# Filler matmuls placed at chosen PSUM bank claims, with several bank claims moved ahead of the tensor engine's data waits

A Trainium2 kernel in raw Bass, reviewed for correctness before it was run.

## The reference

~~~python
import numpy as np
import jax
import jax.numpy as jnp
def _softmax(x, axis=-1):
    return jax.nn.softmax(x, axis=axis)
def _gelu(x):
    return jax.nn.gelu(x, approximate=True)
def _silu(x):
    return jax.nn.silu(x)
def _sigmoid(x):
    return jax.nn.sigmoid(x)
def _layernorm(x, axis=-1, eps=1e-05):
    m = jnp.mean(x, axis=axis, keepdims=True)
    v = jnp.var(x, axis=axis, keepdims=True)
    return (x - m) / jnp.sqrt(v + eps)
def _scatter_add(tgt, idx, src, axis=0):
    return tgt.at[idx].add(src)
def _segment_sum(src, seg, n):
    return jax.ops.segment_sum(src, seg, n)
kernel_name = 'mk_adaln_d1_jaxref_r8_dc744c'
def setup_inputs(seed: int=0):
    np.random.seed(seed)
    _w = jnp.asarray
    def _L0_attn_setup():
        import jax, jax.numpy as jnp
        import numpy as np
        DIM = 128
        N_HEADS = 16
        HEAD_DIM = DIM // N_HEADS
        D_LATENT = 32
        B, T = (1, 512)
        key = jax.random.key(seed)
        ks = jax.random.split(key, 6)
        s = 0.02
        return {'x': jax.random.normal(ks[0], (B, T, DIM), dtype=jnp.float32), 'W_DKV': jax.random.normal(ks[1], (DIM, D_LATENT), dtype=jnp.float32) * s, 'W_UK': jax.random.normal(ks[2], (D_LATENT, DIM), dtype=jnp.float32) * s, 'W_UV': jax.random.normal(ks[3], (D_LATENT, DIM), dtype=jnp.float32) * s, 'W_UQ': jax.random.normal(ks[4], (DIM, DIM), dtype=jnp.float32) * s, 'W_O': jax.random.normal(ks[5], (DIM, DIM), dtype=jnp.float32) * s}
    _L0_attn_in = _L0_attn_setup()
    def _L0_ffn_setup():
        import jax, jax.numpy as jnp
        import numpy as np
        DIM = 128
        DEPTH = 2
        HEADS = 8
        DIM_HEAD = 64
        WINDOW = 64
        INNER = HEADS * DIM_HEAD
        HID = int(DIM * 4 * 2 / 3)
        B, N = (2, 1024)
        QK_SCALE = 8.0
        def shift_token(t):
            t1, t2 = jnp.split(t, 2, axis=-1)
            t2 = jnp.pad(t2, ((0, 0), (1, 0), (0, 0)))[:, :-1]
            return jnp.concatenate([t1, t2], axis=-1)
        def l2norm(t):
            return t / jnp.clip(jnp.linalg.norm(t, axis=-1, keepdims=True), 1e-12)
        def rotate_half(x):
            x1, x2 = jnp.split(x, 2, axis=-1)
            return jnp.concatenate([-x2, x1], axis=-1)
        def rotary_xpos(q, k):
            n = q.shape[-2]
            half_idx = jnp.arange(0, DIM_HEAD, 2, dtype=jnp.float32)
            inv_freq = 1.0 / 10000.0 ** (half_idx / DIM_HEAD)
            t = jnp.arange(n, dtype=jnp.float32)
            freqs = t[:, None] * inv_freq[None, :]
            freqs = jnp.concatenate([freqs, freqs], axis=-1)
            base = (half_idx + 0.4 * DIM_HEAD) / (1.4 * DIM_HEAD)
            power = (t - n // 2) / float(WINDOW // 2)
            scale = base[None, :] ** power[:, None]
            scale = jnp.concatenate([scale, scale], axis=-1)
            cos, sin = (jnp.cos(freqs), jnp.sin(freqs))
            q = q * cos * scale + rotate_half(q) * sin * scale
            k = k * cos / scale + rotate_half(k) * sin / scale
            return (q, k)
        def local_attention(q, k, v):
            b, h, n, d = q.shape
            w = n // WINDOW
            bq = q.reshape(b, h, w, WINDOW, d) * QK_SCALE
            bk = k.reshape(b, h, w, WINDOW, d)
            bv = v.reshape(b, h, w, WINDOW, d)
            def look_around(t):
                p = jnp.pad(t, ((0, 0), (0, 0), (1, 0), (0, 0), (0, 0)))
                return jnp.concatenate([p[:, :, :w], p[:, :, 1:]], axis=3)
            bk, bv = (look_around(bk), look_around(bv))
            bt = jnp.arange(n).reshape(w, WINDOW)
            btp = jnp.pad(bt, ((1, 0), (0, 0)), constant_values=-1)
            btk = jnp.concatenate([btp[:w], btp[1:]], axis=1)
            sim = jnp.einsum('bhwid,bhwjd->bhwij', bq, bk)
            i = bt[:, :, None]
            j = btk[:, None, :]
            mask = (i < j) | (i > j + WINDOW) | (j == -1)
            sim = jnp.where(mask, -jnp.finfo(sim.dtype).max, sim)
            attn = jax.nn.softmax(sim, axis=-1)
            out = jnp.einsum('bhwij,bhwjd->bhwid', attn, bv)
            return out.reshape(b, h, n, d)
        def _layer(x, wqkv, qs, ksc, wo, lg, lb, w1, b1, w2, b2):
            b, n, _ = x.shape
            h = shift_token(x)
            qkv = h @ wqkv
            q, k, v = jnp.split(qkv, 3, axis=-1)
            to_heads = lambda t: t.reshape(b, n, HEADS, DIM_HEAD).transpose(0, 2, 1, 3)
            q, k, v = (to_heads(q), to_heads(k), to_heads(v))
            q = l2norm(q) * qs
            k = l2norm(k) * ksc
            q, k = rotary_xpos(q, k)
            o = local_attention(q, k, v)
            o = o.transpose(0, 2, 1, 3).reshape(b, n, INNER)
            x = x + o @ wo
            h = shift_token(x)
            mu = h.mean(-1, keepdims=True)
            var = h.var(-1, keepdims=True)
            h = (h - mu) / jnp.sqrt(var + 1e-05) * lg + lb
            h = h @ w1 + b1
            a, g = jnp.split(h, 2, axis=-1)
            h = a * jax.nn.gelu(g, approximate=False)
            x = x + h @ w2 + b2
            return x
        key = jax.random.key(seed)
        ks = jax.random.split(key, 6)
        return {'x': jax.random.normal(ks[0], (B, N, DIM), jnp.float32), 'wqkv': jax.random.normal(ks[1], (DEPTH, DIM, 3 * INNER), jnp.float32) * 0.02, 'q_scale': jnp.ones((DEPTH, DIM_HEAD), jnp.float32), 'k_scale': jnp.ones((DEPTH, DIM_HEAD), jnp.float32), 'wo': jax.random.normal(ks[2], (DEPTH, INNER, DIM), jnp.float32) * 0.02, 'ln_g': jnp.ones((DEPTH, DIM), jnp.float32), 'ln_b': jnp.zeros((DEPTH, DIM), jnp.float32), 'w1': jax.random.normal(ks[3], (DEPTH, DIM, 2 * HID), jnp.float32) * 0.02, 'b1': jnp.zeros((DEPTH, 2 * HID), jnp.float32), 'w2': jax.random.normal(ks[4], (DEPTH, HID, DIM), jnp.float32) * 0.02, 'b2': jnp.zeros((DEPTH, DIM), jnp.float32)}
    _L0_ffn_in = _L0_ffn_setup()
    _L0_c = _w((lambda *s: np.random.randn(*s).astype(np.float32) * 0.05)(16, 128))
    _L0_wmod = _w((lambda *s: np.random.randn(*s).astype(np.float32) * 0.05)(128, 6 * 128) * 128 ** (-0.5))
    _d = {'L0_attn_x': _L0_attn_in['x'], 'L0_attn_W_DKV': _L0_attn_in['W_DKV'], 'L0_attn_W_UK': _L0_attn_in['W_UK'], 'L0_attn_W_UV': _L0_attn_in['W_UV'], 'L0_attn_W_UQ': _L0_attn_in['W_UQ'], 'L0_attn_W_O': _L0_attn_in['W_O'], 'L0_ffn_wqkv': _L0_ffn_in['wqkv'], 'L0_ffn_q_scale': _L0_ffn_in['q_scale'], 'L0_ffn_k_scale': _L0_ffn_in['k_scale'], 'L0_ffn_wo': _L0_ffn_in['wo'], 'L0_ffn_ln_g': _L0_ffn_in['ln_g'], 'L0_ffn_ln_b': _L0_ffn_in['ln_b'], 'L0_ffn_w1': _L0_ffn_in['w1'], 'L0_ffn_b1': _L0_ffn_in['b1'], 'L0_ffn_w2': _L0_ffn_in['w2'], 'L0_ffn_b2': _L0_ffn_in['b2'], 'L0_c': _L0_c, 'L0_wmod': _L0_wmod}
    _x0 = _d['L0_attn_x']
    _d['L0_attn_x'] = jax.random.normal(jax.random.fold_in(jax.random.key(seed), 1), (16, 512, 128), dtype=_x0.dtype)
    del _x0
    return _d
def reference(L0_attn_x, L0_attn_W_DKV, L0_attn_W_UK, L0_attn_W_UV, L0_attn_W_UQ, L0_attn_W_O, L0_ffn_wqkv, L0_ffn_q_scale, L0_ffn_k_scale, L0_ffn_wo, L0_ffn_ln_g, L0_ffn_ln_b, L0_ffn_w1, L0_ffn_b1, L0_ffn_w2, L0_ffn_b2, L0_c, L0_wmod):
    def _L0_attn_ref(x, W_DKV, W_UK, W_UV, W_UQ, W_O):
        import jax, jax.numpy as jnp
        import numpy as np
        DIM = 128
        N_HEADS = 16
        HEAD_DIM = DIM // N_HEADS
        D_LATENT = 32
        B, T = (1, 512)
        b, t, d = x.shape
        h, hd = (N_HEADS, HEAD_DIM)
        c_kv = x @ W_DKV
        k = (c_kv @ W_UK).reshape(b, t, h, hd)
        v = (c_kv @ W_UV).reshape(b, t, h, hd)
        q = (x @ W_UQ).reshape(b, t, h, hd)
        scale = 1.0 / jnp.sqrt(jnp.asarray(hd, x.dtype))
        scores = jnp.einsum('bqhd,bkhd->bhqk', q, k) * scale
        causal = jnp.tril(jnp.ones((t, t), dtype=bool))
        scores = jnp.where(causal, scores, jnp.asarray(-jnp.inf, scores.dtype))
        probs = jax.nn.softmax(scores, axis=-1)
        ctx = jnp.einsum('bhqk,bkhd->bqhd', probs, v).reshape(b, t, d)
        return ctx @ W_O
    def _L0_ffn_ref(x, wqkv, q_scale, k_scale, wo, ln_g, ln_b, w1, b1, w2, b2):
        import jax, jax.numpy as jnp
        import numpy as np
        DIM = 128
        DEPTH = 2
        HEADS = 8
        DIM_HEAD = 64
        WINDOW = 64
        INNER = HEADS * DIM_HEAD
        HID = int(DIM * 4 * 2 / 3)
        B, N = (2, 1024)
        QK_SCALE = 8.0
        def shift_token(t):
            t1, t2 = jnp.split(t, 2, axis=-1)
            t2 = jnp.pad(t2, ((0, 0), (1, 0), (0, 0)))[:, :-1]
            return jnp.concatenate([t1, t2], axis=-1)
        def l2norm(t):
            return t / jnp.clip(jnp.linalg.norm(t, axis=-1, keepdims=True), 1e-12)
        def rotate_half(x):
            x1, x2 = jnp.split(x, 2, axis=-1)
            return jnp.concatenate([-x2, x1], axis=-1)
        def rotary_xpos(q, k):
            n = q.shape[-2]
            half_idx = jnp.arange(0, DIM_HEAD, 2, dtype=jnp.float32)
            inv_freq = 1.0 / 10000.0 ** (half_idx / DIM_HEAD)
            t = jnp.arange(n, dtype=jnp.float32)
            freqs = t[:, None] * inv_freq[None, :]
            freqs = jnp.concatenate([freqs, freqs], axis=-1)
            base = (half_idx + 0.4 * DIM_HEAD) / (1.4 * DIM_HEAD)
            power = (t - n // 2) / float(WINDOW // 2)
            scale = base[None, :] ** power[:, None]
            scale = jnp.concatenate([scale, scale], axis=-1)
            cos, sin = (jnp.cos(freqs), jnp.sin(freqs))
            q = q * cos * scale + rotate_half(q) * sin * scale
            k = k * cos / scale + rotate_half(k) * sin / scale
            return (q, k)
        def local_attention(q, k, v):
            b, h, n, d = q.shape
            w = n // WINDOW
            bq = q.reshape(b, h, w, WINDOW, d) * QK_SCALE
            bk = k.reshape(b, h, w, WINDOW, d)
            bv = v.reshape(b, h, w, WINDOW, d)
            def look_around(t):
                p = jnp.pad(t, ((0, 0), (0, 0), (1, 0), (0, 0), (0, 0)))
                return jnp.concatenate([p[:, :, :w], p[:, :, 1:]], axis=3)
            bk, bv = (look_around(bk), look_around(bv))
            bt = jnp.arange(n).reshape(w, WINDOW)
            btp = jnp.pad(bt, ((1, 0), (0, 0)), constant_values=-1)
            btk = jnp.concatenate([btp[:w], btp[1:]], axis=1)
            sim = jnp.einsum('bhwid,bhwjd->bhwij', bq, bk)
            i = bt[:, :, None]
            j = btk[:, None, :]
            mask = (i < j) | (i > j + WINDOW) | (j == -1)
            sim = jnp.where(mask, -jnp.finfo(sim.dtype).max, sim)
            attn = jax.nn.softmax(sim, axis=-1)
            out = jnp.einsum('bhwij,bhwjd->bhwid', attn, bv)
            return out.reshape(b, h, n, d)
        def _layer(x, wqkv, qs, ksc, wo, lg, lb, w1, b1, w2, b2):
            b, n, _ = x.shape
            h = shift_token(x)
            qkv = h @ wqkv
            q, k, v = jnp.split(qkv, 3, axis=-1)
            to_heads = lambda t: t.reshape(b, n, HEADS, DIM_HEAD).transpose(0, 2, 1, 3)
            q, k, v = (to_heads(q), to_heads(k), to_heads(v))
            q = l2norm(q) * qs
            k = l2norm(k) * ksc
            q, k = rotary_xpos(q, k)
            o = local_attention(q, k, v)
            o = o.transpose(0, 2, 1, 3).reshape(b, n, INNER)
            x = x + o @ wo
            h = shift_token(x)
            mu = h.mean(-1, keepdims=True)
            var = h.var(-1, keepdims=True)
            h = (h - mu) / jnp.sqrt(var + 1e-05) * lg + lb
            h = h @ w1 + b1
            a, g = jnp.split(h, 2, axis=-1)
            h = a * jax.nn.gelu(g, approximate=False)
            x = x + h @ w2 + b2
            return x
        for l in range(DEPTH):
            x = _layer(x, wqkv[l], q_scale[l], k_scale[l], wo[l], ln_g[l], ln_b[l], w1[l], b1[l], w2[l], b2[l])
        return x
    x = L0_attn_x
    mod = (_silu(L0_c) @ L0_wmod).reshape(L0_c.shape[0], 6, 1, -1)
    sa, ca, ga, sb, cb, gb = (mod[:, 0], mod[:, 1], mod[:, 2], mod[:, 3], mod[:, 4], mod[:, 5])
    ga = (2 * (ga >= 0) - 1) * jnp.maximum(jnp.abs(ga), 0.25)
    gb = (2 * (gb >= 0) - 1) * jnp.maximum(jnp.abs(gb), 0.25)
    h = _layernorm(x, axis=-1) * (1 + ca) + sa
    x = x + ga * _L0_attn_ref(h, L0_attn_W_DKV, L0_attn_W_UK, L0_attn_W_UV, L0_attn_W_UQ, L0_attn_W_O)
    h = _layernorm(x, axis=-1) * (1 + cb) + sb
    x = x + gb * _L0_ffn_ref(h, L0_ffn_wqkv, L0_ffn_q_scale, L0_ffn_k_scale, L0_ffn_wo, L0_ffn_ln_g, L0_ffn_ln_b, L0_ffn_w1, L0_ffn_b1, L0_ffn_w2, L0_ffn_b2)
    return x
_drawn_inputs = setup_inputs
def setup_inputs(seed=0):
    import zlib
    import numpy as np
    out = dict(_drawn_inputs(seed))
    spreads = {'L0_ffn_q_scale': (1.0, 0.6),
     'L0_ffn_k_scale': (1.0, 0.6),
     'L0_ffn_ln_g': (1.0, 0.6),
     'L0_ffn_ln_b': (0.0, 0.8),
     'L0_ffn_b1': (0.0, 0.8),
     'L0_ffn_b2': (0.0, 0.78)}
    factors = {'L0_attn_W_DKV': 8.0,
     'L0_attn_W_UK': 8.0,
     'L0_attn_W_UV': 8.0,
     'L0_attn_W_UQ': 8.0,
     'L0_attn_W_O': 8.0,
     'L0_ffn_wqkv': 7.653,
     'L0_ffn_wo': 7.653,
     'L0_ffn_w1': 8.0,
     'L0_ffn_w2': 8.0}
    for name, (base, spread) in spreads.items():
        noise = np.random.default_rng([zlib.crc32(name.encode()), seed]).standard_normal(out[name].shape)
        drawn = base * np.exp(spread * noise) if base else spread * noise
        out[name] = jnp.asarray(drawn.astype(out[name].dtype))
    for name, factor in factors.items():
        out[name] = (out[name] * factor).astype(out[name].dtype)
    return out
~~~

## The kernel before

This version passed the check below.

Parts that the change does not touch are left out, as marked.

~~~python
from contextlib import ExitStack
import concourse.bass as bass
import numpy as np
from concourse import mybir
F32 = mybir.dt.float32
BF16 = mybir.dt.bfloat16
ALU = mybir.AluOpType
ACT = mybir.ActivationFunctionType
AX_X = mybir.AxisListType.X
P = 128
T = 512
NT = T // P
B = 16
H1, D1 = 16, 8
R1 = H1 // 2
G1 = H1 // 4
SLOTS = 7
EDGE = D1 * SLOTS
H2, D2 = 8, 64
NP2 = H2 // 2
HID = 341
CH = [(0, 128), (128, 128), (256, 85)]
DEPTH = 2
EPS = 1e-5
EXP_AND_LN = "natural_log_exp_and_others"
GELU = "gelu_and_others"
MASKED = -1e37
SC1 = float(D1) ** -0.5
QK_SCALE = 8.0
NORM_SCALE = 2.0 ** 20
MAX_INVERSE = 1e12
S2 = 2
BANKS = 8
HALF = P // 2
MAX_UNITS = [[(0, 0, 0), (2, 0, P)], [(3, 0, 0)], [(1, 0, 0), (1, 1, 2 * P)], [(0, 1, 0), (2, 1, P)], [(3, 1, 0)]]
SCORE_UNITS = [[(0, 0, 0)], [(0, 1, 0)], [(1, 0, 0), (3, 0, 3 * P)], [(1, 1, 0), (3, 1, 3 * P)], [(2, 0, 0), (2, 1, 2 * P)]]
UNITS = len(MAX_UNITS)
OFF = [0, 512, 1024, 896]
Q_PART = [0, 1, 2, 0, 1, 0, 1]
K_PART = [1, 2, 0, 2, 0, 0, 1]
SPREADS = 16 * 2 * 2 * SLOTS
SHIFTS = {("scale", 1): 0, ("wout", 0): 1, ("down", 0): 2, ("wout", 1): 3}
def steps():
    units = [[("max", g, i) for i in range(UNITS)] for g in range(G1)] + [[], []]
    out = [("keep",), ("values",)] + units[0] + [("rows1", 0)] + units[1] + [("rows1", 1)]
# ... lines 46 to 70 left out
PLACES = {
# ... lines 72 to 98 left out
TURNS = {
# ... lines 100 to 117 left out
}
def merged(engine):
    names = [steps()[i] for i in PLACES[engine]]
    rest = [iter([(b, name) for k in range(B // S2 + 1) for back, name in names for b in [s + S2 * (k - back)] if 0 <= b < B])
# ... lines 122 to 129 left out
ORDER = {engine: merged(engine) for engine in PLACES}
FIRST_BANKS = ("012300131042043604634603420630434062402640264204624062360426624062423222232646726041722674072460642036304324"
# ... lines 132 to 137 left out
               "602640367435465254565042425624014502146172054106123243012030346352031020410671716402674507275204727024064026"
               "016423060270246470246452034620626046706026042701475405654505246465064234526340316254320367647236272747016203"
               "202632453534620456274070420747240260246236045262472406072406014250642646206726246204723071021610121406061260"
               "450146502536410542567607456474702716475464054235352046230143631640363460420462452067424634602034602016470264"
               "262402342462406345031041210141602021420670162704752610764723203672636303452647646276017170264012630434064303"
               "604624602672401626036042436042450614206202642362602640367435465254565042425624014502146172054106123243012030"
               "346352031020410671716402674507275204727024064026016423060270246470246452034620626046706026042701475405654505"
               "246465064234526340316254320367647236272747016203202632453534620456274070420747240260246236045262472406072406"
               "014250642646206726246204723071021610121406061260450146502536410542567607456474702716475464054235352046230143"
               "631640363460420462452067424634602034602016470264262402342462406345031041210141602021420670162704752610764723"
               "203672636303452647646276017170264012630434064303604624602672401626036042436042450614206202642362602640367435"
               "465254565042425624014502146172054106123243012030346352031020410671716402674507275204727024064026016423060270"
               "246470246452034620626046706026042701475405654505246465064234526340316254320367647236272747016203202632453534"
               "620456274070420747240260246236045262472406072406014250642646206726246204723071021610121406062601450645121465"
               "102332130122054246401010520110510510410140512010234206677601000626454245015010000001540222")
class Sem:
    def __init__(self, each, per):
        self.each, self.per = each, per
    def __getitem__(self, s):
        return self.each[s]
    def at(self, b, count):
        return self.each[b % S2], self.per * (b // S2) + count
class Banks:
    def __init__(self, ps, full):
        self.ps, self.full = ps, full
        self.n, self.last, self.used = [0] * BANKS, [[] for _ in range(BANKS)], {}
        self.firsts = iter(FIRST_BANKS)
    def view(self, k, count):
        return self.ps[:, k, :] if count == 1 else self.ps[:, k:k + 2, :].rearrange("p a n -> p (a n)")
    def take(self, pe, key, readers, count=1):
        k = int(next(self.firsts))
        for sem, value in dict.fromkeys(self.last[k] + self.last[k + count - 1]):
            pe.wait_ge(sem, value)
        self.last[k:k + count] = [readers] * count
        self.n[k] += 1
        self.used[key] = (k, self.n[k], count)
        return self.view(k, count), self.full[k]
    def wait(self, eng, key):
        k, n, count = self.used[key]
        eng.wait_ge(self.full[k], n)
        return self.view(k, count)
def build(nc, x, wdkv, wuk, wuv, wuq, wo1, wqkv, q_scale, k_scale, wo, ln_g, ln_b, w1, b1, w2, b2,
          cond, wmod, c_f32, c_bits, c_rot, c_edge, out):
    with ExitStack() as ctx:
        def sb(name, shape, dt=F32):
            return ctx.enter_context(nc.sbuf_tensor(name, shape, dt))
        def sem(name):
            return ctx.enter_context(nc.semaphore(name))
        def sems(name):
            return [sem(f"{name}{s}") for s in range(S2)]
        cf = sb("cf", [P, 3, P])
        ident, centre, mean = cf[:, 0, :], cf[:, 1, :], cf[:, 2, :]
        cb = sb("cb", [P, 6 * P + T], BF16)
# ... lines 191 to 213 left out
        Q = [sb(f"Q{s}", [P, NP2 * T]) for s in range(S2)]
# ... lines 215 to 218 left out
        V = [sb(f"V{s}", [P, NT * H2 * D2]) for s in range(S2)]
# ... lines 220 to 244 left out
        VB = [a[:, 4 * T:4 * T + NT * H2 * D2].rearrange("p (t h d) -> p t h d", t=NT, d=D2) for a in flat]
        turned = 4 * T + NT * H2 * D2
        PT = [a[:, turned:turned + 3 * T].rearrange("p (i n) -> p i n", n=T) for a in flat]
# ... lines 248 to 254 left out
        ps = ctx.enter_context(nc.psum_tensor("ps", [P, BANKS, T], F32))
# ... lines 256 to 296 left out
        vb_r = Sem(sems("vb_r"), 16 * 2 * DEPTH)
        wm_r = Sem(sems("wm_r"), 8)
        wb_r = Sem(sems("wb_r"), 8)
        we_r = Sem(sems("we_r"), 16)
        pt_r = Sem(sems("pt_r"), 16)
        share_r = Sem(sems("share_r"), 16)
        part_r = Sem(sems("part_r"), 16)
        c2_r = Sem(sems("c2_r"), 8)
        hres_r = Sem(sems("hres_r"), 4)
        ge_r = Sem(sems("ge_r"), 6)
        hid_r = Sem(sems("hid_r"), 6)
        fin_r = Sem(sems("fin_r"), 1)
        on_r = Sem(sems("on_r"), 1)
        stored = Sem(sems("stored"), 16)
        banks = Banks(ps, full)
        edge = c_edge.bitcast(BF16).rearrange("p (h n) -> p h n", n=T)
        x_v = x.rearrange("b (t p) c -> b p t c", p=P)
        out_v = out.rearrange("b (t p) c -> b p t c", p=P)
        prep = flat[1]
        dkv = prep[:, 0:32]
        uk = prep[0:32, 32:160]
        uv = prep[0:32, 160:288]
        dkvT = prep[0:32, 288:416]
        wq_raw = prep[:, 416:544]
        cnat = prep[0:B, 544:672]
        cT, ce, cr, csil = (prep[:, 672 + i * B:672 + (i + 1) * B] for i in range(4))
        wm = prep[:, 736:736 + 6 * P]
        scl = prep[:, 1504:1504 + DEPTH * 2 * D2].rearrange("p (l j d) -> p l j d", l=DEPTH, j=2)
        rot_raw = prep[:, 1760:1760 + NT * 4 * D2].rearrange("p (t j d) -> p t j d", t=NT, j=4)
        LATE = 6 + 4 * DEPTH + 2 + 3 * DEPTH + 1
        gab = vec[:, 0:2 * B].rearrange("p (j b) -> p j b", j=2)
        gsg = vec[:, 2 * B:4 * B].rearrange("p (j b) -> p j b", j=2)
        lgb = vec[:, 4 * B:4 * B + 2 * DEPTH].rearrange("p (l j) -> p l j", j=2)
        with nc.Block() as block:
            @block.tensor
            def _(pe):
                def transposes(dst, src):
                    for t in range(NT):
                        mm = pe.transpose(dst[:, t * P:(t + 1) * P], src(t), ident)
                    return mm
                def masked(bank, blocks, causal, left, right, rows, products):
                    quads = [(half, r) for half in range(2) for r in range(2)]
                    for half, r in quads:
# ... lines 340 to 355 left out
                def step(b, kind, *a):
                    s = b % S2
                    if kind == "load":
                        bank, full = banks.take(pe, (b, "xT"), [xt_r.at(b, 1)])
                        pe.wait_ge(*x_in.at(b, 16))
                        if b == 0:
                            pe.wait_ge(ld_const, 16)
                            pe.wait_ge(zeroed, BANKS // 2)
                            pe.wait_ge(filled, 2 + 2 * S2)
                        transposes(bank, lambda t: xn[s][:, t, :]).then_inc(full, 1)
                        if b == 0:
                            bank, full = banks.take(pe, "narrow", [(prep_act, 3)])
                            pe.wait_ge(ld_kv, 16 * 4)
                            pe.wait_ge(ld_cond, 16 * 2)
                            pe.transpose(bank[0:32, 0:P], dkv, ident)
                            pe.transpose(bank[:, P:P + B], cnat, ident[0:B, 0:B]).then_inc(full, 1)
                    elif kind == "center":
                        n, = a
                        if n == 0:
                            pe.wait_ge(*xt_r.at(b, 1))
                        elif n == 1:
                            pe.wait_ge(*x1_r.at(b, 1))
                        else:
                            pe.wait_ge(*hsa_r.at(b, 2 * (n - 2) + 2))
                            pe.wait_ge(*hsp_r.at(b, 2 * (n - 2) + 2))
                        bank, full = banks.take(pe, (b, "xc", n), [sq_r[n].at(b, max(n, 1))] + [y_r[n].at(b, 1)] * (n < 2))
                        src = xT1 if n == 0 else (xT if n == 1 else hs)[s][:, :]
                        pe.matmul(bank, centre, src, start=True, stop=True).then_inc(full, 1)
                        if b == 0 and n == 0:
                            bank, full = banks.take(pe, "factors", [(prep_act, 5), (prep_dve, 5)], 2)
                            pe.wait_ge(prep_act, 1)
                            pe.matmul(bank[:, 0:P], dkvT, uk, start=True, stop=True)
                            pe.matmul(bank[:, P:2 * P], dkvT, uv, start=True, stop=True)
                            pe.wait_ge(prep_dve, 4)
                            for j in range(6):
                                mm = pe.matmul(bank[:, T + j * B:T + (j + 1) * B], wm[:, j * P:(j + 1) * P], csil, start=True, stop=True)
                            mm.then_inc(full, 1)
                    elif kind == "spread":
                        n, = a
                        bank, full = banks.take(pe, (b, "var", n), [rs_r[n].at(b, 2 * max(n, 1) - 1)])
                        pe.wait_ge(*sq_r[n].at(b, max(n, 1)))
                        pe.matmul(bank, mean, (sq[s] if n else sq1), start=True, stop=True).then_inc(full, 1)
                        if b == 0 and n == 0:
                            bank, full = banks.take(pe, "added", [(prep_act, 6)])
# ... lines 400 to 404 left out
                    elif kind == "proj":
                        i, = a
                        pe.wait_ge(*y_r[0].at(b, 1))
                        bank, full = banks.take(pe, (b, "qk", i), [hi_r.at(b, i + 1), res_r.at(b, i + 1)])
                        pe.matmul(bank, (Wq, Wk)[i][:, :], y1, start=True, stop=True).then_inc(full, 1)
                    elif kind == "values":
                        bank, full = banks.take(pe, (b, "v"), [v1_r.at(b, 1)])
# ... lines 412 to 470 left out
                        bank, full = banks.take(pe, (b, "turn", g), [cn_r.at(b, g + 1)])
                        pe.wait_ge(*cg_r.at(b, g + 1))
                        transposes(bank, lambda t: cg[s][:, g, t * P:(t + 1) * P]).then_inc(full, 1)
                    elif kind == "join":
                        bank, full = banks.take(pe, (b, "join"), [ct_r.at(b, 1)])
                        pe.wait_ge(*cn_r.at(b, 4))
                        transposes(bank, lambda t: cn[s][:, t, :]).then_inc(full, 1)
                    elif kind == "out":
                        bank, full = banks.take(pe, (b, "out"), [x1_r.at(b, 1)])
                        pe.wait_ge(*ct_r.at(b, 1))
                        if b < S2:
                            pe.wait_ge(ld_late, 16 * LATE)
                        pe.matmul(bank, Wo1[:, :], y[s][:, :], start=True, stop=True).then_inc(full, 1)
                    elif kind == "qkv":
                        l, t = a
                        if t == 0:
                            pe.wait_ge(*hsa_r.at(b, 2 * l + 1))
                            pe.wait_ge(*hsp_r.at(b, 2 * l + 1))
                        n = NT * l + t + 1
                        lhs = hs[s][:, t * P:(t + 1) * P]
                        bank, full = banks.take(pe, (b, "qkv", l, t), [t_r.at(b, 3 * n)], 2)
                        pe.matmul(bank[:, 0:T], lhs, Wqkv[:, l, 0:T], start=True, stop=True)
                        pe.matmul(bank[:, T:2 * T], lhs, Wqkv[:, l, T:2 * T], start=True, stop=True).then_inc(full, 1)
                    elif kind == "v":
                        l, t = a
                        n = NT * l + t + 1
                        lhs = hs[s][:, t * P:(t + 1) * P]
                        if t == 0:
                            pe.wait_ge(*hsa_r.at(b, 2 * l + 1))
                            pe.wait_ge(*hsp_r.at(b, 2 * l + 1))
                        bank, full = banks.take(pe, (b, "v2", l, t), [v2_r.at(b, n)])
                        pe.matmul(bank, lhs, Wqkv[:, l, 2 * T:3 * T], start=True, stop=True).then_inc(full, 1)
                    elif kind in ("qheads", "kheads"):
                        l, t = a
                        n = NT * l + t + 1
                        if kind == "qheads":
                            pe.wait_ge(*sum_r.at(b, n))
                            bank, full = banks.take(pe, (b, "qT", l, t), [qt_r.at(b, n)])
                            src = t1[s][t % 3][:, 0:T]
                        else:
                            pe.wait_ge(*rot_r.at(b, n))
                            bank, full = banks.take(pe, (b, "kT", l, t), [kt_r.at(b, n)])
                            src = t1[s][t % 3][:, T:2 * T]
                        transposes(bank, lambda p: src[:, p * P:(p + 1) * P]).then_inc(full, 1)
                    elif kind == "wscore":
                        l, p = a
                        n = NP2 * l + p
                        bank, full = banks.take(pe, (b, "wscore", l, p), [we_r.at(b, 2 * n + 2)], 2)
                        if p == 0:
                            pe.wait_ge(*qt_r.at(b, NT * (l + 1)))
                            pe.wait_ge(*kt_r.at(b, NT * (l + 1)))
                        for half in range(2):
                            for r in range(2):
                                rows = slice(D2 * r, D2 * r + D2)
                                pe.matmul(bank[D2 * half:D2 * half + D2, r * T:(r + 1) * T], identb[rows, rows],
                                          band_q[half][rows, :], start=True, stop=False, skip_group_check=True)
                        for t in range(NT):
# ... lines 528 to 531 left out
                                    k0 = max(q0 - D2, 0)
                                    wd = q0 + D2 - k0
                                    mm = pe.matmul(bank[D2 * half:D2 * half + D2, r * T + (t + 1) * P - wd:r * T + (t + 1) * P],
                                                   Q2[s][rows, p, q0:q0 + D2], K2[s][rows, p, k0:k0 + wd],
                                                   start=False, stop=True, skip_group_check=True)
                        mm.then_inc(full, 1)
                    elif kind == "pturn":
                        l, p, r = a
                        n = NP2 * l + p
                        bank, full = banks.take(pe, (b, "pturn", l, p, r), [pt_r.at(b, 2 * n + r + 1)])
                        pe.wait_ge(*part_r.at(b, 2 * n + r + 1))
                        transposes(bank, lambda t: P2[s][2 * (p % 3) + r][:, t * P:(t + 1) * P]).then_inc(full, 1)
                    elif kind == "wctx":
                        l, p = a
                        n = NP2 * l + p
                        if p == 0:
                            pe.wait_ge(*v2_r.at(b, NT * (l + 1)))
                            pe.wait_ge(*vb_r.at(b, 16 * 2 * (l + 1)))
                        bank, full = banks.take(pe, (b, "pv", l, p), [c2_r.at(b, n + 1)])
                        pe.wait_ge(*pt_r.at(b, 2 * n + 2))
                        for t in range(NT):
                            for half, val in enumerate((VB, V2)):
                                q0 = t * P + half * D2
                                for r in range(2):
                                    mm = pe.matmul(bank[D2 * r:D2 * r + D2, q0:q0 + D2], val[s][:, t, 2 * p + r, :],
                                                   PT[s][:, (2 * n + r) % 3, q0:q0 + D2], start=True, stop=True,
                                                   skip_group_check=True)
                        mm.then_inc(full, 1)
                    elif kind == "wout":
                        l, = a
                        bank, full = banks.take(pe, (b, "wout", l), [hres_r.at(b, 2 * l + 1)])
                        pe.wait_ge(*c2_r.at(b, NP2 * (l + 1)))
                        for p in range(NP2):
                            mm = pe.matmul(bank, Wo[:, l, p, :], ctx2[s][:, p, :], start=(p == 0), stop=(p == NP2 - 1))
                        mm.then_inc(full, 1)
                    elif kind == "hid":
                        l, c = a
                        c0, cn_ = CH[c]
                        n = 3 * l + c + 1
                        if c == 0:
                            pe.wait_ge(*y_r[l + 2].at(b, l + 2))
                            if b < S2:
                                pe.wait_ge(prep_act, 10)
                        bank, full = banks.take(pe, (b, "gate", l, c), [ge_r.at(b, n)])
                        pe.matmul(bank[0:cn_, :], W1[:, l, HID + c0:HID + c0 + cn_], y[s][:, :],
                                  start=True, stop=True).then_inc(full, 1)
                        bank, full = banks.take(pe, (b, "hid", l, c), [hid_r.at(b, n)])
                        pe.matmul(bank[0:cn_, :], W1[:, l, c0:c0 + cn_], y[s][:, :], start=True, stop=True).then_inc(full, 1)
                    elif kind == "down":
                        l, = a
                        bank, full = banks.take(pe, (b, "down", l), [hres_r.at(b, 2 * l + 2)])
                        for c, (c0, cn_) in enumerate(CH):
                            pe.wait_ge(*hid_r.at(b, 3 * l + c + 1))
                            mm = pe.matmul(bank, W2[0:cn_, l, c, :], hid[s][0:cn_, c, :], start=(c == 0), stop=(c == 2))
                        mm.then_inc(full, 1)
                    elif kind == "final":
                        bank, full = banks.take(pe, (b, "final"), [on_r.at(b, 1)])
                        pe.wait_ge(*fin_r.at(b, 1))
                        transposes(bank, lambda t: xT[s][:, t * P:(t + 1) * P]).then_inc(full, 1)
                for b, name in ORDER["PE"]:
                    step(b, *name)
            @block.scalar
            def _(act):
                def step(b, kind, *a):
                    s = b % S2
                    if kind == "load":
                        if b:
                            act.wait_ge(*keep_r.at(b - 1, 1))
                            act.wait_ge(*sq_r[0].at(b - 1, 1))
                        act.activation(xT1, banks.wait(act, (b, "xT")), ACT.Copy).then_inc(xt_r[s], 1)
                        if b == 0:
# ... lines 603 to 607 left out
                    elif kind == "center":
                        n, = a
                        bank = banks.wait(act, (b, "xc", n))
                        if n == 0 and b:
                            act.wait_ge(*spread_r.at(b - 1, SPREADS))
                        act.activation((sq[s] if n else sq1), bank, ACT.Square).then_inc(sq_r[n][s], 1)
                        if b == 0 and n == 0:
                            bank = banks.wait(act, "factors")
# ... lines 616 to 618 left out
                    elif kind == "spread":
                        n, = a
                        dst = (rs[s] if n else rs1)
                        act.activation(dst, banks.wait(act, (b, "var", n)), ACT.Ln, bias=eps[:, 0:1]).then_inc(rs_r[n][s], 1)
                        act.wait_ge(*rs_r[n].at(b, 2 * max(n, 1) - 1))
                        act.activation(dst, dst, ACT.Exp, scale=-0.5).then_inc(rs_r[n][s], 1)
                        if b == 0 and n == 0:
# ... lines 626 to 633 left out
                    elif kind == "values":
                        if b >= S2:
                            act.wait_ge(*c2_r.at(b, 0))
                        src = banks.wait(act, (b, "v")).rearrange("p (t h d) -> p t h d", t=NT, h=H1)
                        for t in range(NT):
# ... lines 639 to 669 left out
                    elif kind == "qkv":
                        l, t = a
                        n = NT * l + t
                        if l or t:
                            act.wait_ge(*ss_r.at(b, n))
                        act.activation(sqk[s], banks.wait(act, (b, "qkv", l, t)), ACT.Square).then_inc(sqk_r[s], 1)
                    elif kind == "v":
                        l, t = a
                        act.activation(V2[s][:, t, :, 0:D2], banks.wait(act, (b, "v2", l, t)).rearrange("p (h d) -> p h d", d=D2),
                                       ACT.Copy).then_inc(v2_r[s], 1)
                    elif kind == "norm":
                        l, t = a
# ... lines 682 to 705 left out
                    elif kind == "wctx":
                        l, p = a
                        act.activation(ctx2[s][:, p, :], banks.wait(act, (b, "pv", l, p)), ACT.Copy).then_inc(c2_r[s], 1)
                    elif kind == "hid":
                        l, c = a
                        c0, cn_ = CH[c]
                        if c == 0:
                            act.preload_act_table_set(GELU)
                            if b < S2:
                                act.wait_ge(prep_dve, 13)
                        bank = banks.wait(act, (b, "gate", l, c))
                        if c == 2:
                            act.wait_ge(*hid_r.at(b, 3 * l + 1))
                        act.activation(gel[s][0:cn_, c % 2, :], bank[0:cn_, :], ACT.Gelu,
                                       bias=B1[0:cn_, l, 1, c:c + 1]).then_inc(ge_r[s], 1)
                        if c == 2:
                            act.preload_act_table_set(EXP_AND_LN)
                    shift = SHIFTS.get((kind, *a))
                    if shift is not None:
                        if shift == 0:
                            act.wait_ge(*y_r[1].at(b, 1))
                            act.activation(hs[s][0:D2, :], y[s][0:D2, :], ACT.Identity,
                                           bias=mod[0:D2, 3, b:b + 1]).then_inc(hsa_r[s], 1)
                        else:
                            act.wait_ge(*hres_r.at(b, shift))
                            act.activation(hs[s][0:D2, :], hT[s][0:D2, :], ACT.Copy).then_inc(hsa_r[s], 1)
                act.preload_act_table_set(EXP_AND_LN)
                for b, name in ORDER["ACT"]:
                    step(b, *name)
            @block.vector
            def _(dve):
                def split_max(b, n, k, hi, lo):
                    s = b % S2
                    dve.tensor_copy(hi, k).then_inc(nmh_r[s], 1)
                    dve.wait_ge(*nmh_r.at(b, n + 1))
                    dve.tensor_tensor(lo, k, hi, ALU.subtract).then_inc(nml_r[s], 1)
                def step(b, kind, *a):
                    s = b % S2
                    if kind == "load" and b == 0:
# ... lines 745 to 748 left out
                        dve.wait_ge(prep_act, 3)
                        dve.tensor_scalar(ce, ce, 1.0, None, ALU.add).then_inc(prep_dve, 1)
                        dve.wait_ge(prep_dve, 2)
                        dve.reciprocal(cr, ce).then_inc(prep_dve, 1)
                        dve.wait_ge(prep_dve, 3)
                        dve.tensor_tensor(csil, cT, cr, ALU.mult).then_inc(prep_dve, 1)
                    elif kind == "center" and b == 0 and a[0] == 0:
                        bank = banks.wait(dve, "factors")
                        dve.tensor_copy(mod[:, :, :].rearrange("p j b -> p (j b)"), bank[:, T:T + 6 * B]).then_inc(prep_dve, 1)
                        dve.wait_ge(prep_dve, 5)
                        dve.tensor_scalar(mod[:, 1::3, :], mod[:, 1::3, :], 1.0, None, ALU.add).then_inc(prep_dve, 1)
                    elif kind == "keep" and b == 0:
                        dve.wait_ge(ld_late, 16 * LATE)
# ... lines 762 to 770 left out
                    elif kind == "values" and b == 0:
                        gates = mod[:, 2::3, :]
                        dve.wait_ge(prep_dve, 6)
                        dve.tensor_scalar(gsg, gates, 0.0, None, ALU.is_ge).then_inc(prep_dve, 1)
                        dve.wait_ge(prep_dve, 7)
                        dve.tensor_scalar(gsg, gsg, 2.0, -1.0, ALU.mult, ALU.add).then_inc(prep_dve, 1)
                        dve.wait_ge(prep_dve, 8)
                        dve.tensor_tensor(gab, gates, gsg, ALU.mult).then_inc(prep_dve, 1)
                        dve.wait_ge(prep_dve, 9)
                        dve.tensor_scalar(gab, gab, 0.25, None, ALU.max).then_inc(prep_dve, 1)
                        dve.wait_ge(prep_dve, 10)
                        dve.tensor_tensor(gates, gab, gsg, ALU.mult).then_inc(prep_dve, 1)
# ... lines 783 to 786 left out
                        for l in range(DEPTH):
                            dve.tensor_scalar(W1[:, l, :], W1[:, l, :], lgb[:, l, 0:1], None, ALU.mult).then_inc(prep_dve, 1)
                    elif kind == "scale":
                        n, = a
                        dve.wait_ge(*rs_r[n].at(b, 2 * max(n, 1)))
                        if n < 2:
                            if b < S2:
                                dve.wait_ge(prep_dve, 6)
                            if n == 0 and b:
                                dve.wait_ge(*v1_r.at(b - 1, 1))
                                dve.wait_ge(*res_r.at(b - 1, 2))
                                dve.wait_ge(*hi_r.at(b - 1, 2))
                            dve.scalar_tensor_tensor(y[s][:, :] if n else y1, banks.wait(dve, (b, "xc", n)), mod[:, 3 * n + 1, b:b + 1],
                                                     (rs[s] if n else rs1), ALU.mult, ALU.mult).then_inc(y_r[n][s], 1)
                        else:
                            dve.tensor_tensor(y[s][:, :], hs[s][:, :], rs[s], ALU.mult).then_inc(y_r[n][s], 1)
                    elif kind == "proj":
                        i, = a
# ... lines 805 to 810 left out
                    elif kind == "max":
                        g, u = a
                        if g == 0 and u == 0 and b >= S2:
                            dve.wait_ge(*nml_r.at(b, 0))
                        src = banks.wait(dve, (b, "max", g, u)).rearrange("p (r n) -> p r n", r=2)
                        if u == 2:
                            dve.tensor_reduce(nm[s][:, 1, 4 * g:4 * g + 4].rearrange("p (i r) -> p r i", r=2),
                                              src.rearrange("p r (i n) -> p r i n", i=2), AX_X, ALU.max, negate=True).then_inc(nm_r[s], 1)
                        else:
                            for qt, i, o in MAX_UNITS[u]:
# ... lines 821 to 847 left out
                    elif kind == "rotate":
                        l, t = a
                        n = NT * l + t
                        i = t % 3
                        bank = banks.wait(dve, (b, "qkv", l, t))
                        dve.wait_ge(*sqk_r.at(b, n + 1))
                        if n == 0 and b < S2:
                            dve.wait_ge(prep_rot, 6 * DEPTH)
                        if t >= 3:
                            banks.wait(dve, (b, "qT", l, t - 3))
                            banks.wait(dve, (b, "kT", l, t - 3))
                        qk = bank.rearrange("p (j h d) -> p j h d", j=2, h=H2)
                        cos = rot[:, l, 0, t, :, :].unsqueeze(2).broadcast_to([P, 2, H2, D2])
                        dve.tensor_tensor(t1[s][i].rearrange("p (j h d) -> p j h d", j=2, h=H2), qk, cos,
                                          ALU.mult).then_inc(t_r[s], 1)
                        if n:
                            dve.wait_ge(*sum_r.at(b, n))
                        for half in range(2):
                            o, q = half * 32, (1 - half) * 32
                            sin = rot[:, l, 1, t, :, o:o + 32].unsqueeze(2).broadcast_to([P, 2, H2, 32])
                            dve.tensor_tensor(t2[s].rearrange("p (j h d) -> p j h d", j=2, h=H2)[:, :, :, o:o + 32],
                                              qk[:, :, :, q:q + 32], sin, ALU.mult).then_inc(t_r[s], 1)
                        dve.tensor_reduce(nrm[s][:, i, 0, :], sqk[s].rearrange("p (h d) -> p h d", d=D2), AX_X,
                                          ALU.add).then_inc(ss_r[s], 1)
                    elif kind == "wscore":
# ... lines 873 to 877 left out
                        dst = wm2[s][:, :, 2 * p:2 * p + 2].rearrange("p t r -> p r t")
                        dve.tensor_reduce(dst, src, AX_X, ALU.max, negate=True).then_inc(wm_r[s], 1)
                        dve.wait_ge(*wm_r.at(b, n + 1))
                        if p == 0:
# ... lines 882 to 886 left out
                    elif kind == "pturn":
                        l, p, r = a
                        n = NP2 * l + p
                        if 2 * p + r >= 3:
                            banks.wait(dve, (b, "pv", l, (2 * p + r - 3) // 2))
                        bank = banks.wait(dve, (b, "pturn", l, p, r))
                        dve.tensor_copy(PT[s][:, (2 * n + r) % 3, :], bank).then_inc(pt_r[s], 1)
# ... lines 894 to 906 left out
                    elif kind == "hid":
                        l, c = a
                        c0, cn_ = CH[c]
                        dve.wait_ge(*ge_r.at(b, 3 * l + c + 1))
                        bank = banks.wait(dve, (b, "hid", l, c))
                        dve.scalar_tensor_tensor(hid[s][0:cn_, c, :], bank[0:cn_, :], B1[0:cn_, l, 0, c:c + 1],
# ... lines 913 to 924 left out
                    if shift is not None:
                        if shift == 0:
                            dve.wait_ge(*y_r[1].at(b, 1))
                            dve.tensor_scalar(hs[s][D2:P, 1:T], y[s][D2:P, 0:T - 1], mod[D2:P, 3, b:b + 1], None,
                                              ALU.add).then_inc(hsp_r[s], 1)
                        else:
                            dve.wait_ge(*hres_r.at(b, shift))
                            dve.tensor_copy(hs[s][D2:P, 1:T], hT[s][D2:P, 0:T - 1]).then_inc(hsp_r[s], 1)
                for i in range(0, BANKS, 2):
                    dve.memset(ps[:, i:i + 2, :].rearrange("p a n -> p (a n)"), 0.0).then_inc(zeroed, 1)
                for b, name in ORDER["DVE"]:
                    step(b, *name)
            @block.gpsimd
            def _(pool):
                def step(b, kind, *a):
                    s = b % S2
                    if kind == "keep":
# ... lines 942 to 945 left out
                    elif kind == "values":
                        if b >= S2:
                            banks.wait(pool, (b - S2, "pv", DEPTH - 1, NP2 - 1))
                        pool.memset(V1[s][:, :, :, D1:16], 0.0).then_inc(vone_r[s], 1)
                        pool.wait_ge(*vone_r.at(b, 1))
# ... lines 951 to 958 left out
                    elif kind == "rotate":
                        l, t = a
                        pool.wait_ge(*t_r.at(b, 3 * (NT * l + t + 1)))
                        pool.tensor_tensor(t1[s][t % 3], t1[s][t % 3], t2[s], ALU.add).then_inc(sum_r[s], 1)
                    elif kind == "scale" and a[0] == 1:
# ... lines 964 to 1063 left out
def constants():
# ... lines 1065 to 1072 left out
    band_q = np.tile(np.where(in_band, 0.0, MASKED), (1, NT + 1))
# ... lines 1074 to 1089 left out
_INS = ["L0_attn_x", "L0_attn_W_DKV", "L0_attn_W_UK", "L0_attn_W_UV", "L0_attn_W_UQ", "L0_attn_W_O", "L0_ffn_wqkv",
        "L0_ffn_q_scale", "L0_ffn_k_scale", "L0_ffn_wo", "L0_ffn_ln_g", "L0_ffn_ln_b", "L0_ffn_w1", "L0_ffn_b1",
        "L0_ffn_w2", "L0_ffn_b2", "L0_c", "L0_wmod"]
def kernel(**inputs):
# ... lines 1094 to 1099 left out
    for name, a in given:
        arrays[f"in_{name}"] = a
        args.append(nc.dram_tensor(f"in_{name}", a.shape, mybir.dt.from_np(a.dtype), kind="ExternalInput").ap())
    out = nc.dram_tensor("out", (B, T, P), F32, kind="ExternalOutput").ap()
# ... lines 1104 to 1107 left out
~~~

## The change

The tensor engine's clock drops after idle stretches, so the change gives it throwaway work where it would otherwise wait for data. `FILLS` names bank claims by position in `FIRST_BANKS` and gives a number of dummy bf16 matmuls for each. `take` issues them into the bank just claimed, and the real product then overwrites them. In `center`, `qkv`, `v`, `qheads`, `kheads`, `wctx` and the gate part of `hid`, the claim moves ahead of the operand waits so that the fillers run during the wait.

~~~diff
--- before.py
+++ after.py
@@ -149,8 +149,14 @@
                "465254565042425624014502146172054106123243012030346352031020410671716402674507275204727024064026016423060270"
                "246470246452034620626046706026042701475405654505246465064234526340316254320367647236272747016203202632453534"
                "620456274070420747240260246236045262472406072406014250642646206726246204723071021610121406062601450645121465"
                "102332130122054246401010520110510510410140512010234206677601000626454245015010000001540222")
+FILLS = {
+    12: 118, 19: 7, 73: 2, 74: 2, 80: 8, 100: 2, 193: 1, 340: 1, 378: 4, 487: 1, 634: 1, 672: 4, 781: 1, 928: 1,
+    966: 4, 1075: 1, 1222: 1, 1260: 4, 1369: 1, 1516: 1, 1554: 4, 1663: 1, 1810: 1, 1848: 4, 1957: 1, 2104: 1, 2142:
+    4, 2251: 1, 2282: 10, 2288: 1, 2289: 1, 2315: 1, 2322: 3, 2324: 8, 2325: 2, 2334: 5, 2335: 3, 2336: 1, 2341: 4,
+    2343: 1, 2348: 1, 2350: 4, 2357: 2,
+}
 class Sem:
     def __init__(self, each, per):
         self.each, self.per = each, per
     def __getitem__(self, s):
@@ -160,19 +166,24 @@
 class Banks:
     def __init__(self, ps, full):
         self.ps, self.full = ps, full
         self.n, self.last, self.used = [0] * BANKS, [[] for _ in range(BANKS)], {}
-        self.firsts = iter(FIRST_BANKS)
+        self.firsts, self.fills = enumerate(FIRST_BANKS), None
     def view(self, k, count):
         return self.ps[:, k, :] if count == 1 else self.ps[:, k:k + 2, :].rearrange("p a n -> p (a n)")
     def take(self, pe, key, readers, count=1):
-        k = int(next(self.firsts))
+        i, k = next(self.firsts)
+        k = int(k)
         for sem, value in dict.fromkeys(self.last[k] + self.last[k + count - 1]):
             pe.wait_ge(sem, value)
         self.last[k:k + count] = [readers] * count
         self.n[k] += 1
         self.used[key] = (k, self.n[k], count)
+        for _ in range(FILLS.get(i, 0)):
+            self.fill(pe, self.view(k, 1))
         return self.view(k, count), self.full[k]
+    def fill(self, pe, bank):
+        pe.matmul(bank, *self.fills, start=True, stop=True)
     def wait(self, eng, key):
         k, n, count = self.used[key]
         eng.wait_ge(self.full[k], n)
         return self.view(k, count)
@@ -308,8 +319,10 @@
         fin_r = Sem(sems("fin_r"), 1)
         on_r = Sem(sems("on_r"), 1)
         stored = Sem(sems("stored"), 16)
         banks = Banks(ps, full)
+        constants = cf[:, :, :].bitcast(BF16).rearrange("p a n -> p (a n)")
+        banks.fills = constants[:, 0:P], constants[:, 0:T]
         edge = c_edge.bitcast(BF16).rearrange("p (h n) -> p h n", n=T)
         x_v = x.rearrange("b (t p) c -> b p t c", p=P)
         out_v = out.rearrange("b (t p) c -> b p t c", p=P)
         prep = flat[1]
@@ -370,16 +383,16 @@
                             pe.transpose(bank[0:32, 0:P], dkv, ident)
                             pe.transpose(bank[:, P:P + B], cnat, ident[0:B, 0:B]).then_inc(full, 1)
                     elif kind == "center":
                         n, = a
+                        bank, full = banks.take(pe, (b, "xc", n), [sq_r[n].at(b, max(n, 1))] + [y_r[n].at(b, 1)] * (n < 2))
                         if n == 0:
                             pe.wait_ge(*xt_r.at(b, 1))
                         elif n == 1:
                             pe.wait_ge(*x1_r.at(b, 1))
                         else:
                             pe.wait_ge(*hsa_r.at(b, 2 * (n - 2) + 2))
                             pe.wait_ge(*hsp_r.at(b, 2 * (n - 2) + 2))
-                        bank, full = banks.take(pe, (b, "xc", n), [sq_r[n].at(b, max(n, 1))] + [y_r[n].at(b, 1)] * (n < 2))
                         src = xT1 if n == 0 else (xT if n == 1 else hs)[s][:, :]
                         pe.matmul(bank, centre, src, start=True, stop=True).then_inc(full, 1)
                         if b == 0 and n == 0:
                             bank, full = banks.take(pe, "factors", [(prep_act, 5), (prep_dve, 5)], 2)
@@ -482,35 +495,35 @@
                             pe.wait_ge(ld_late, 16 * LATE)
                         pe.matmul(bank, Wo1[:, :], y[s][:, :], start=True, stop=True).then_inc(full, 1)
                     elif kind == "qkv":
                         l, t = a
+                        n = NT * l + t + 1
+                        lhs = hs[s][:, t * P:(t + 1) * P]
+                        bank, full = banks.take(pe, (b, "qkv", l, t), [t_r.at(b, 3 * n)], 2)
                         if t == 0:
                             pe.wait_ge(*hsa_r.at(b, 2 * l + 1))
                             pe.wait_ge(*hsp_r.at(b, 2 * l + 1))
-                        n = NT * l + t + 1
-                        lhs = hs[s][:, t * P:(t + 1) * P]
-                        bank, full = banks.take(pe, (b, "qkv", l, t), [t_r.at(b, 3 * n)], 2)
                         pe.matmul(bank[:, 0:T], lhs, Wqkv[:, l, 0:T], start=True, stop=True)
                         pe.matmul(bank[:, T:2 * T], lhs, Wqkv[:, l, T:2 * T], start=True, stop=True).then_inc(full, 1)
                     elif kind == "v":
                         l, t = a
                         n = NT * l + t + 1
                         lhs = hs[s][:, t * P:(t + 1) * P]
+                        bank, full = banks.take(pe, (b, "v2", l, t), [v2_r.at(b, n)])
                         if t == 0:
                             pe.wait_ge(*hsa_r.at(b, 2 * l + 1))
                             pe.wait_ge(*hsp_r.at(b, 2 * l + 1))
-                        bank, full = banks.take(pe, (b, "v2", l, t), [v2_r.at(b, n)])
                         pe.matmul(bank, lhs, Wqkv[:, l, 2 * T:3 * T], start=True, stop=True).then_inc(full, 1)
                     elif kind in ("qheads", "kheads"):
                         l, t = a
                         n = NT * l + t + 1
                         if kind == "qheads":
+                            bank, full = banks.take(pe, (b, "qT", l, t), [qt_r.at(b, n)])
                             pe.wait_ge(*sum_r.at(b, n))
-                            bank, full = banks.take(pe, (b, "qT", l, t), [qt_r.at(b, n)])
                             src = t1[s][t % 3][:, 0:T]
                         else:
+                            bank, full = banks.take(pe, (b, "kT", l, t), [kt_r.at(b, n)])
                             pe.wait_ge(*rot_r.at(b, n))
-                            bank, full = banks.take(pe, (b, "kT", l, t), [kt_r.at(b, n)])
                             src = t1[s][t % 3][:, T:2 * T]
                         transposes(bank, lambda p: src[:, p * P:(p + 1) * P]).then_inc(full, 1)
                     elif kind == "wscore":
                         l, p = a
@@ -543,12 +556,12 @@
                         transposes(bank, lambda t: P2[s][2 * (p % 3) + r][:, t * P:(t + 1) * P]).then_inc(full, 1)
                     elif kind == "wctx":
                         l, p = a
                         n = NP2 * l + p
+                        bank, full = banks.take(pe, (b, "pv", l, p), [c2_r.at(b, n + 1)])
                         if p == 0:
                             pe.wait_ge(*v2_r.at(b, NT * (l + 1)))
                             pe.wait_ge(*vb_r.at(b, 16 * 2 * (l + 1)))
-                        bank, full = banks.take(pe, (b, "pv", l, p), [c2_r.at(b, n + 1)])
                         pe.wait_ge(*pt_r.at(b, 2 * n + 2))
                         for t in range(NT):
                             for half, val in enumerate((VB, V2)):
                                 q0 = t * P + half * D2
@@ -567,13 +580,13 @@
                     elif kind == "hid":
                         l, c = a
                         c0, cn_ = CH[c]
                         n = 3 * l + c + 1
+                        bank, full = banks.take(pe, (b, "gate", l, c), [ge_r.at(b, n)])
                         if c == 0:
                             pe.wait_ge(*y_r[l + 2].at(b, l + 2))
                             if b < S2:
                                 pe.wait_ge(prep_act, 10)
-                        bank, full = banks.take(pe, (b, "gate", l, c), [ge_r.at(b, n)])
                         pe.matmul(bank[0:cn_, :], W1[:, l, HID + c0:HID + c0 + cn_], y[s][:, :],
                                   start=True, stop=True).then_inc(full, 1)
                         bank, full = banks.take(pe, (b, "hid", l, c), [hid_r.at(b, n)])
                         pe.matmul(bank[0:cn_, :], W1[:, l, c0:c0 + cn_], y[s][:, :], start=True, stop=True).then_inc(full, 1)
~~~

## The check

The check is the build for the chip, then a run in the instruction-level simulator with its race detector on. The run must end, and the outputs must be finite and agree with the reference within bounds. The ways it can end:

A. it passes
B. a data race: two accesses to the same memory (SBUF, PSUM or DRAM) that nothing orders, a PSUM bank conflict among them
C. a semaphore race: a wait that different increments can meet, or an increment or clear that is not ordered with a wait and can change what the wait sees
D. deadlock or hang: instructions wait on each other for ever, whether the build finds the cycle, the simulator stops, or the run times out
E. NaN or inf turns up in an output or on the way
F. wrong values: finite, but they differ from the reference by more than the check allows
G. a read of memory that was never written or still holds another tile's data, or an access out of bounds
H. the build refuses the kernel: no space, an operand or instruction that the hardware rules do not allow, or a check of the builder such as low-precision accumulation
I. the chip stops the program with an error

## The review, before the run

**Fill writes against earlier readers (most risk).** A fill writes `self.view(k, 1)` as soon as `take` has waited on `self.last[k] + self.last[k + count - 1]`. Waits that follow the claim no longer protect this write, so each visible reader list must cover every reader of its bank.
- `xc`, n < 2: the ACT Square is `sq_r` and the DVE multiply is `y_r`; both are listed. For n ≥ 2 the multiply reads `hs`, so `sq_r` alone is enough.
- `qkv`: only `t_r.at(b, 3 * n)` is listed, but ACT also reads the bank. DVE runs `dve.wait_ge(*sqk_r.at(b, n + 1))` before the first of its three products, so `t_r` implies the Square.
- `wscore`: `we_r` is listed. The DVE maximum comes first because it supplies the exponent's shift; the ACT lines for this are not shown.
- `v2`, `pturn`, `pv`, `gate` and `hid` each have one reader, and its semaphore is listed.
- `narrow`, `factors` and `added` sit near the start. The first fill is claim 12, on bank 0, last claimed at position 9. Banks 1 and 3 are reclaimed without fills at positions 6 and 7.

For a claim of two banks only the first is filled, and both banks' readers have been awaited. A single claim on the upper half of an old pair is safe because `self.last[k:k + count] = [readers] * count` records both banks.

**Fill writes against later readers.** Fills carry no increment. `full[k]` is still raised once per claim, by the last real product. Matmuls complete in program order, so `n[k]` and `wait` keep their meaning. Existing groups of transposes already signal only on the last instruction.

**Accumulation state.** Each fill is `start=True, stop=True` and leaves no group open. The real group begins with its own `start=True`, which, as the Trainium skill's PSUM page states, clears the written bits for that bank and the quadrants written. `wscore` begins with its band product, and `wout` and `down` start at their first term. Banks held arbitrary old data before this change too, so nothing can depend on zeros left by the initial memset. In the last chunk, gate rows beyond 85 are not read.

**Moved waits.** In each moved block the PE passes the same set of waits before its real product, and no increment lies between them. The order of `take` calls is unchanged, including `xc` before `factors` and gate before `hid`, so `FIRST_BANKS` maps as before. `n` and `lhs` are defined before use. No new cycle can form. The visible semaphores on the moved paths each have one incrementing compute engine, except `vb_r`, which DMAs raise and whose wait names the total, `16 * 2 * (l + 1)`, so the new order does not make a wait ambiguous.

**Operands.** `cf` is [128, 3, 128] fp32. Its bf16 view is [128, 3, 256], flattened to 768 columns; the slices take 128 and 512. The output is [128, 512] fp32, exactly one bank. The view covers the identity and the centring matrix. The values 1, 0, 127/128 and -1/128 all have a zero low half in fp32, so every bf16 half is finite. If some reader touches rows that its product leaves unwritten, it finds finite numbers. `ld_const` and `zeroed` are awaited in the first `load`, well before claim 12. No visible code writes `cf` again.

**Python.** `enumerate` yields `(i, k)` and `k` is converted to an integer. `banks.fills` is set before the block is traced. The local name `constants` hides the module function only inside `build`, which receives its constants as arguments. The table adds 229 matmuls in all.

**Least trust.** The reader lists in the unshown claims (first-attention scores and context) deserve the least. An incomplete list previously masked by a later wait would now be exposed by a fill. Every list that can be read is complete, and the unshown ones follow the same pattern.

A 0.88, B 0.05, C 0.01, D 0.01, E 0.01, F 0.01, G 0.01, H 0.02, I 0.00

Forecast: A.

## The result

The version passed the check. It also gave the right result on a Trainium2 chip.

## Why

The version passed the check and gave the right result on a chip. The printed code accounts for most of why the fillers are harmless.

**Fills against earlier readers.** In `take`, the loop `for sem, value in dict.fromkeys(self.last[k] + self.last[k + count - 1])` runs before `self.fill(pe, self.view(k, 1))`. A fill therefore starts only after the previous owner's readers have signalled, provided that list is complete.

The hardest case is `qkv`. ACT squares the bank and DVE multiplies from it three times, yet the list holds only `t_r.at(b, 3 * n)`. DVE passes `dve.wait_ge(*sqk_r.at(b, n + 1))` before the first product, and each trip gives `t_r` three increments, one for the cosine product and two for the sine products. The value `3 * n` thus marks the last read, with the Square before it. A list with `3 * n - 2` could have let a later fill or product overwrite the bank during the sine products (not run).

For `xc` with n below 2, both readers are listed, `sq_r` and `y_r`. For later n the DVE multiply takes `hs` and leaves the bank alone, so `sq_r` suffices.

**Fills against later readers.** `fill` has no `.then_inc`. `self.n[k] += 1` counts one per claim, and in every printed claim `full[k]` rises once, on the last real product. Had the fill carried an increment, a consumer's `eng.wait_ge(self.full[k], n)` could have passed on filler values (not run).

**Filler values in the bank.** The real products that follow overwrite them. Single products carry `start=True`, sums begin with `start=(p == 0)` or `start=(c == 0)`, and `wscore` begins with its band product. The Trainium skill's PSUM page says that a first matmul clears the written bits of its bank and quadrants and overwrites what it writes. Partial products such as `bank[0:cn_, :]` are read over the same rows by the Gelu.

**Operands of the fills.** Claim 0 happens in `load` before `pe.wait_ge(ld_const, 16)` and `pe.wait_ge(zeroed, BANKS // 2)`. A key 0 in `FILLS` would have read `cf` and written a bank without those waits (not run). The smallest key is 12, so every fill comes after both. The bf16 view has 768 columns per partition and the slices take 128 and 512. The output of 512 fp32 columns is exactly one bank.

**Moved claims.** In each moved block the tensor engine meets the same waits before its next signalling instruction, and the fills in between signal nothing. No other engine sees the tensor engine's increments in another order, so no new cycle arises. The order of `take` calls is unchanged. That matters because `FIRST_BANKS` is read by position: exchanging two claims could have given each the other's bank and fill count (not run).

**Two-bank claims.** Only the first bank is filled, while both banks' readers are awaited. `self.last[k:k + count] = [readers] * count` records the pair in both entries.

The evidence does not settle everything. Several claims of the first attention are omitted, and so are the reads of some printed claims, such as `qT`, `kT`, `out`, `wout` and `down`, so those reader lists cannot be checked line by line. The pass with the race detector on speaks for them. No timing is shown, so whether the fillers keep the clock up is open.

## On a chip

The check counts a PSUM bank conflict among the races it looks for, and it reported none. On the chip, two engines that meet in one bank and quadrant are not arbitrated: the Trainium skill's PSUM page says that this raises an error and that colliding reads mostly return wrong data. Here the run on a Trainium2 chip gave the right result, so correctness was confirmed for that run. Nothing shown says whether the fillers made the kernel faster.

## The review in hindsight

The forecast of A was right. The deciding step was to read each claim's list as the only guard left for a fill: "Waits that follow the claim no longer protect this write, so each visible reader list must cover every reader of its bank." The `qkv` case was then closed through the `sqk_r` wait on DVE instead of being assumed. The check that the first fill is claim 12, after `ld_const` and `zeroed`, closed the start of the kernel.

Two statements went further than the printed code. In "The values 1, 0, 127/128 and -1/128 all have a zero low half" the arithmetic holds, but that `cf` contains those values was inferred from the names `ident` and `centre`, with the code that builds the constants left out. The output values did not depend on it where the real products overwrite the filler values, though ending E also counts a NaN or inf on the way. "Every list that can be read is complete" is the other: the reads of `qT`, `kT`, `out`, `wout` and `down`, among others, are in lines left out. The closing remark that the unshown lists follow the same pattern was likewise an assumption, but it was named as the place of least trust.

## What to carry to other kernels

When throwaway work is put into a buffer at the moment it is claimed, check that the claim's own waits cover every reader of the previous contents, since waits placed later no longer protect it. Check that the extra work raises no semaphore and leaves only finite numbers, that the real work overwrites all that the result uses afterwards, and that its operands are loaded before the first place it can run. If buffers are handed out from a list by position, confirm that moving a claim within its step keeps the order of claims.
